# A change to a kernel

A Trainium2 kernel in raw Bass. Each change is traced through the code before it is run; then its result is given, and at the end why.

## The inputs

The reference program's inputs, by name, type and shape:

~~~text
x: float32 [128, 128, 2048]
cond_128: float32 [128, 128]
fside_S_0: float32 [128]
L0_cond_W0: float32 [128, 128]
L0_cond_b0: float32 [128]
L0_cond_W1: float32 [128, 128]
L0_cond_b1: float32 [128]
L0_cond_W2: float32 [128, 8]
L0_cond_b2: float32 [8]
L0_cond_weight: float32 [8, 128, 128, 1]
L0_cond_bias_k: float32 [8, 128]
L1_cond_weight: float32 [128, 32, 9]
L1_cond_c_weight: float32 [128, 128]
L2_cond_W0: float32 [128, 128]
L2_cond_b0: float32 [128]
L2_cond_W1: float32 [128, 128]
L2_cond_b1: float32 [128]
L2_cond_W2: float32 [128, 8]
L2_cond_b2: float32 [8]
L2_cond_weight: float32 [8, 128, 128, 1]
L2_cond_bias_k: float32 [8, 128]
L3_cond_weight: float32 [128, 32, 9]
L3_cond_c_weight: float32 [128, 128]
~~~

## The kernel

This version passes the check below. Parts that the changes do not touch are left out, as marked.

~~~python
import concourse.bass as bass
from concourse import mybir
from contextlib import ExitStack
def build_cond_resid(nc, x, emb_t, mlp_w, mlp_b, w2_in, b2_in, mix_w, mix_b, conv_w, ctx_w, side, consts, scratch, out):
    fp32 = mybir.dt.float32
    f32r = mybir.dt.float32r
    ALU = mybir.AluOpType
    ACT = mybir.ActivationFunctionType
    AX_X = mybir.AxisListType.X
    B, C, T = x.shape
    PAIRS = B // 2
    PH = 4
    G = 4
    CG = C // G
    N = T // PH
    OFF = 3
    K = mix_b.shape[0]
    NL = 4
    Q = 4
    QW = C * C // Q
    QB = QW // N
    HALO = N + 2
    HIGH, LOW = 0, 1
    LOADS = 9
    ctx = ExitStack()
    with ctx:
        def sb(name, shape, dt=fp32):
            return ctx.enter_context(nc.sbuf_tensor(name, shape, dt))
        def sem(name):
            return ctx.enter_context(nc.semaphore(name))
        x_t = sb("x_t", [128, 2, T])
        pw = sb("pw", [128, 2, 2, PH, N], f32r)
        cv = sb("cv", [128, 2, 2, G, HALO], f32r)
        chan = sb("chan", [128, 2, PH, N])
        chan_out = sb("chan_out", [128, PH, 2, N])
        ph_in = {1: sb("ph_in1", [128, G, 2, N]), 3: sb("ph_in3", [128, G, 2, N])}
        out_t = sb("out_t", [128, 2, T])
# ... lines 38 to 41 left out
        bias_table = sb("bias_table", [128, B, NL * G])
        ps = ctx.enter_context(nc.psum_tensor("ps", [128, 8, N], fp32))
        conv_raw = sb("conv_raw", [128, G * OFF * 128])
        consts_sb = sb("consts_sb", [128, 134])
        ident = consts_sb[:, 0:128]
        w_low = consts_sb[:, 128:129]
        a_low = consts_sb[:, 129:130]
        in_quarter = consts_sb[:, 130:134]
        small_sb = sb("small_sb", [128, 64])
        def flat(tile, pattern):
            return tile[:].rearrange(f"lane {pattern} -> lane ({pattern})")
        mix_raw = flat(x_t, "s t")
        mix_high = flat(pw, "s r p n")[:, 0:QW]
        mix_parts = flat(cv, "s r g n")[:, 0:QW]
        room_r = flat(cv, "s r g n")[:, QW:]
        stage = [flat(chan_out, "p s n"), flat(out_t, "s t"), flat(ph_in[1], "g s n"), flat(ph_in[3], "g s n")]
        room = flat(chan, "s p n")
        taken = {id(room): 0, id(room_r): 0, id(small_sb): 0}
        def part_of(where, tile, shape, pattern=None):
            width = 1
            for n in shape[1:]:
                width *= n
            first = taken[id(where)]
            taken[id(where)] += width
            view = tile[0:shape[0], first:first + width]
            names = "abcd"[:len(shape) - 1]
            return view if len(shape) == 2 else view.rearrange(
                f"p ({' '.join(names)}) -> p {' '.join(names)}", **dict(zip(names, shape[1:])))
        emb_sb = part_of(room, room, [128, B])
        mlp_w_sb = part_of(room, room, [128, 4, 128])
        mix_b_sb = part_of(room, room, [K, 2, 128])
        ctx_w_sb = part_of(room, room, [128, 2, G, 128])
        hidden0 = part_of(room, room, [128, 2, B])
        hidden1 = part_of(room, room, [128, 2, B])
        att_rep = part_of(room, room, [128, 2, 128])
        att_t = part_of(room, room, [128, 2, B])
        att_high = part_of(room_r, room_r, [128, 2, B])
        att_parts = part_of(room_r, room_r, [128, 2, B])
        att_q = part_of(room_r, room_r, [128, 2, Q, B])
        small = small_sb[:]
        mlp_b_sb = part_of(small_sb, small, [128, 4])
        w2_sb = part_of(small_sb, small, [128, 2, K])
        b2_sb = part_of(small_sb, small, [128, 2, K])
        side_sb = part_of(small_sb, small, [128, G])
        logits = sb("logits", [128, 2, K])
        expo = sb("expo", [128, 2, K])
        top, neg_max, total, inv = (sb(n, [128, 2]) for n in ("top", "neg_max", "total", "inv"))
        small_in = sem("small_in")
        mix_in = sem("mix_in")
        conv_in = sem("conv_in")
        hid0_mm, ctx_mm, hid1_mm = sem("hid0_mm"), sem("ctx_mm"), sem("hid1_mm")
        logit_mm, att_t_mm, mix_b_mm = sem("logit_mm"), sem("att_t_mm"), sem("mix_b_mm")
        agg_mm = sem("agg_mm")
        hid0_set, hid1_set, expo_set = sem("hid0_set"), sem("hid1_set"), sem("expo_set")
        mix_high_set, conv_high_set = sem("mix_high_set"), sem("conv_high_set")
        agg_act = sem("agg_act")
        dve_chain = sem("dve_chain")
        logits_set, ctx_read, att_set = sem("logits_set"), sem("ctx_read"), sem("att_set")
        att_t_set, att_q_set, mix_b_read = sem("att_t_set"), sem("att_q_set"), sem("mix_b_read")
        mix_set, conv_ident_set, conv_set = sem("mix_set"), sem("conv_ident_set"), sem("conv_set")
        agg_dve = sem("agg_dve")
        agg_set = sem("agg_set")
        zeros_set = sem("zeros_set")
        stored = [sem(f"stored{s}") for s in range(Q)]
        x_in = [sem(f"x_in{s}") for s in range(2)]
        m_in = {l: sem(f"m_in{l}") for l in (0, 2)}
        ph_moved = {l: [sem(f"ph_moved{l}_{g}") for g in range(G)] for l in (1, 3)}
# ... lines 109 to 119 left out
        BACK_ACT = {1: (0, 2), 3: (0,)}
        BACK_DVE = {1: (1, 3), 3: (1, 2, 3)}
        LOW_DVE = {1: (1, 2, 3), 3: (0, 1, 2)}
        LOW_POOL = {1: (0,), 3: (3,)}
        def nth(j, s, k, mine=(0, 1, 2, 3)):
            return len(mine) * (2 * j + s) + mine.index(k) + 1
        def steps(engine, step):
            for i in range(-1, 3):
                step(i, False)
            with engine.Fori(3, PAIRS - 2) as i:
                step(i, True)
            for i in range(PAIRS - 2, PAIRS + 2):
                step(i, False)
        def has(i, inner, lag):
            return inner or 0 <= i - lag < PAIRS
        def bias_col(layer, s, g, p0=0, p1=128):
            return bias[layer][p0:p1, s, g:g + 1]
        block = ctx.enter_context(nc.Block())
        @block.sync
        def _(sp):
            small_loads = ((emb_sb, emb_t), (mlp_w_sb, mlp_w), (mlp_b_sb, mlp_b), (w2_sb, w2_in), (b2_sb, b2_in),
                           (mix_b_sb, mix_b), (ctx_w_sb, ctx_w), (side_sb, side), (consts_sb[:], consts))
            assert len(small_loads) == LOADS
            for dst, src in small_loads:
                sp.dma_start(dst, src).then_inc(small_in, 16)
            sp.dma_start(mix_raw, mix_w[0]).then_inc(mix_in, 16)
            sp.dma_start(conv_raw[:], conv_w[0]).then_inc(conv_in, 16)
            sp.wait_ge(mix_set, 1)
            sp.dma_start(mix_raw, mix_w[1]).then_inc(mix_in, 16)
            sp.wait_ge(conv_set, 1)
            sp.dma_start(conv_raw[:], conv_w[1]).then_inc(conv_in, 16)
            def store_quarter(n):
                sp.wait_ge(agg_set, n + 1)
                sp.dma_start(scratch[n // Q][:, n % Q * QW:(n % Q + 1) * QW], stage[n % Q]).then_inc(stored[n % Q], 16)
            def load_matrices(l, j):
                sp.dma_start(m_raw[l][:], scratch[l // 2][bass.ds(2 * j, 2)].rearrange("s (i o) -> i s o", i=C)).then_inc(m_in[l], 16)
            def load_x(j, s):
                sp.dma_start(x_t[:, s, :], x[2 * j + s]).then_inc(x_in[s], 16)
            for n in range(Q):
                store_quarter(n)
            sp.wait_ge(mix_set, 2)
            for s in range(2):
                load_x(0, s)
            for q in range(Q):
                sp.wait_ge(stored[q], 16)
            load_matrices(0, 0)
            for n in range(Q, 2 * Q):
                store_quarter(n)
            for q in range(Q):
                sp.wait_ge(stored[q], 32)
            load_matrices(2, 0)
            def to_phases(layer, j):
                for g in range(G):
                    for p in range(PH):
                        if g == 0:
                            sp.wait_ge(evac[layer - 1], nth(j, 1, p))
                        sp.dma_start(ph_in[layer][CG * p:CG * (p + 1), g], chan_out[CG * g:CG * (g + 1), p]).then_inc(ph_moved[layer][g], 16)
            def wait_parts(layer, j):
                sp.wait_ge(low_pool[layer], nth(j, 1, LOW_POOL[layer][-1], LOW_POOL[layer]))
                sp.wait_ge(low_dve[layer], nth(j, 1, LOW_DVE[layer][-1], LOW_DVE[layer]))
            def store_out(j, s):
                sp.wait_ge(back_act[3], nth(j, s, BACK_ACT[3][-1], BACK_ACT[3]))
                sp.wait_ge(back_dve[3], nth(j, s, BACK_DVE[3][-1], BACK_DVE[3]))
                sp.dma_start(out[2 * j + s], out_t[:, s, :]).then_inc(out_done[s], 16)
            def step(i, inner):
                if has(i, inner, 0):
                    if inner or i >= 1:
                        wait_parts(1, i - 1)
                    to_phases(1, i)
                if has(i, inner, 2):
                    store_out(i - 2, 0)
                    store_out(i - 2, 1)
                if has(i, inner, 1):
                    if has(i, inner, 2):
                        wait_parts(3, i - 2)
                    to_phases(3, i - 1)
                if inner or 1 <= i < PAIRS:
                    sp.wait_ge(m_set[2], i)
                    load_matrices(2, i)
                if inner or -1 <= i < PAIRS - 2:
                    sp.wait_ge(m_set[0], i + 2)
                    load_matrices(0, i + 2)
                    for s in range(2):
                        sp.wait_ge(low_pool[0], nth(i + 1, s, PH - 1))
                        load_x(i + 2, s)
            steps(sp, step)
            for s in range(2):
                sp.wait_ge(out_done[s], 16 * PAIRS)
        @block.tensor
        def _(pe):
            pe.wait_ge(small_in, 16 * LOADS)
            for l in range(2):
                nc.tensor.matmul(ps[:, l, 0:B], mlp_w_sb[:, 2 * l, :], emb_sb, start=True, stop=True).then_inc(hid0_mm, 1)
            for l in range(2):
                for g in range(G):
# ... lines 215 to 222 left out
            for l in range(2):
                pe.wait_ge(att_set, l + 1)
                nc.tensor.matmul(ps[:, l, 0:B], att_rep[:, l, :], ident, start=True, stop=True).then_inc(att_t_mm, 1)
            for l in range(2):
                pe.wait_ge(att_t_set, l + 1)
                nc.tensor.matmul(ps[:, 4 + l, 0:B], mix_b_sb[:, l, :], att_t[0:K, l, :], start=True, stop=True).then_inc(mix_b_mm, 1)
            pe.wait_ge(att_q_set, 1)
            pe.wait_ge(ctx_read, 2)
            pe.wait_ge(mix_b_read, 2)
            for n in range(2 * Q):
                pe.wait_ge(mix_set, n // Q + 1)
                for m in range(QB):
                    if n > 0:
                        pe.wait_ge((agg_act, agg_dve)[m % 2], (n - 1) * (QB // 2) + m // 2 + 1)
                    nc.tensor.matmul(ps[:, m, :], att_q[:, n // Q, n % Q, :], mix_parts[:, m * N:(m + 1) * N],
                                     start=True, stop=True).then_inc(agg_mm, 1)
            pe.wait_ge(conv_set, 2)
            pe.wait_ge(zeros_set, 1)
            pe.wait_ge(agg_act, Q * QB)
            pe.wait_ge(agg_dve, Q * QB)
            def pointwise(layer, j, s, wait_bank):
                for p in range(PH):
                    pe.wait_ge(low_pool[layer], nth(j, s, p))
                    wait_bank(p)
                    for n, (m, a) in enumerate(((HIGH, HIGH), (HIGH, LOW), (LOW, HIGH))):
                        last = nc.tensor.matmul(ps[:, p, :], m_parts[layer][:, m, s, :], pw[:, s, a, p, :],
                                                start=(n == 0), stop=(n == 2))
                    last.then_inc(mm[layer], 1)
            def convolution(layer, j, s, wait_bank):
                passes = [(w, a, o) for o in range(OFF) for w, a in ((HIGH, HIGH), (HIGH, LOW), (LOW, HIGH))]
                for g in range(G):
                    if g in LOW_DVE[layer]:
                        pe.wait_ge(low_dve[layer], nth(j, s, g, LOW_DVE[layer]))
                    else:
                        pe.wait_ge(low_pool[layer], nth(j, s, g, LOW_POOL[layer]))
                    wait_bank(g)
                    for n, (w, a, o) in enumerate(passes):
                        last = nc.tensor.matmul(ps[:, 4 + g, :], conv_parts[layer][:, w, g, o, :], cv[:, s, a, g, o:o + N],
                                                start=(n == 0), stop=(n == len(passes) - 1))
                    last.then_inc(mm[layer], 1)
            def evacuated(layer, j, s):
                return lambda p: pe.wait_ge(evac[layer], nth(j, s, p))
            def taken_back(layer, j, s):
                def wait(g):
                    if g in BACK_ACT[layer]:
                        pe.wait_ge(back_act[layer], nth(j, s, g, BACK_ACT[layer]))
                    else:
                        pe.wait_ge(back_dve[layer], nth(j, s, g, BACK_DVE[layer]))
                return wait
            def free(k):
                pass
            def step(i, inner):
                now, last, before = has(i, inner, 0), has(i, inner, 1), has(i, inner, 2)
                if now:
                    pe.wait_ge(m_set[0], i + 1)
                    pointwise(0, i, 0, evacuated(2, i - 2, 1) if before else evacuated(0, i - 1, 1) if i else free)
                if before:
                    convolution(3, i - 2, 0, taken_back(1, i - 1, 1) if last else taken_back(3, i - 3, 1))
                if now:
                    pointwise(0, i, 1, evacuated(0, i, 0))
                if before:
                    convolution(3, i - 2, 1, taken_back(3, i - 2, 0))
                if last:
                    pe.wait_ge(m_set[2], i)
                    pointwise(2, i - 1, 0, evacuated(0, i, 1) if now else evacuated(2, i - 2, 1))
                if now:
                    convolution(1, i, 0, taken_back(3, i - 2, 1) if before else taken_back(1, i - 1, 1) if i else free)
                if last:
                    pointwise(2, i - 1, 1, evacuated(2, i - 1, 0))
                if now:
                    convolution(1, i, 1, taken_back(1, i, 0))
            steps(pe, step)
        @block.scalar
        def _(act):
# ... lines 297 to 300 left out
            for l in range(2):
                act.wait_ge(hid1_mm, l + 1)
                nc.scalar.activation(hidden1[:, l, :], ps[:, 4 + l, 0:B], ACT.Gelu,
                                     bias=mlp_b_sb[:, 2 * l + 1:2 * l + 2]).then_inc(hid1_set, 1)
            for l in range(2):
                act.wait_ge(logits_set, l + 1)
                nc.scalar.activation(expo[:, l, :], logits[:, l, :], ACT.Exp, bias=neg_max[:, l:l + 1],
                                     accum_out=total[:, l:l + 1]).then_inc(expo_set, 1)
            for l in range(2):
                act.wait_ge(mix_in, 16 * (l + 1))
                if l:
                    act.wait_ge(mix_set, l)
                nc.scalar.copy(mix_high, mix_raw).then_inc(mix_high_set, 1)
                act.wait_ge(conv_ident_set, l + 1)
                nc.scalar.copy(conv_parts[2 * l + 1][:, HIGH].rearrange("p g o m -> p (g o m)"), conv_raw[:]).then_inc(conv_high_set, 1)
                for n in range(l * Q, (l + 1) * Q):
                    if n >= Q:
                        act.wait_ge(stored[n % Q], 16)
                    for m in range(0, QB, 2):
                        act.wait_ge(agg_mm, n * QB + m + 1)
                        nc.scalar.copy(stage[n % Q][:, m * N:(m + 1) * N], ps[:, m, :]).then_inc(agg_act, 1)
            def wait_moved(layer, j):
                for g in range(G):
                    act.wait_ge(ph_moved[layer][g], 16 * PH * (j + 1))
            def evacuate(layer, j, s):
                if s == 0:
                    act.wait_ge(bias_set[layer], j + 1)
                for p in range(PH):
                    act.wait_ge(mm[layer], nth(j, s, p))
                    nc.scalar.activation(chan_out[:, p, s, :], ps[:, p, :], ACT.Identity,
                                         bias=bias_col(layer, s, 0)).then_inc(evac[layer], 1)
            def back(layer, j, s, g, dst):
                act.wait_ge(mm[layer], nth(j, s, g))
                for p in range(PH):
                    last = nc.scalar.activation(dst[CG * g:CG * (g + 1), p, :], ps[CG * p:CG * (p + 1), 4 + g, :],
                                                ACT.Identity, bias=bias_col(layer, s, g, CG * p, CG * (p + 1)))
                last.then_inc(back_act[layer], 1)
# ... lines 338 to 345 left out
            def step(i, inner):
                out_v = out_t[:].rearrange("c s (n p) -> c s p n", p=PH)
                now, last, before = has(i, inner, 0), has(i, inner, 1), has(i, inner, 2)
                def evac0(s):
                    if now:
                        if s == 0:
                            if before:
                                wait_moved(3, i - 2)
                            elif i == 1:
                                wait_moved(1, 0)
                            else:
                                act.wait_ge(stored[0], 32)
                        evacuate(0, i, s)
                def evac2(s):
                    if last:
# ... lines 361 to 366 left out
                def back3(s, g):
                    if before:
                        if g == BACK_ACT[3][0]:
                            if s == 0:
                                act.wait_ge(bias_set[3], i - 1)
                            if inner or i > 2:
                                act.wait_ge(out_done[s], 16 * (i - 2))
                        back(3, i - 2, s, g, out_v[:, s])
                def back1(s, g):
                    if now:
                        if s == 0 and g == BACK_ACT[1][0]:
                            act.wait_ge(bias_set[1], i + 1)
                        back(1, i, s, g, chan[:, s])
                def chan_high(s, phases):
                    if last:
                        if phases[0] == 0:
                            act.wait_ge(back_act[1], nth(i - 1, s, BACK_ACT[1][-1], BACK_ACT[1]))
                            act.wait_ge(back_dve[1], nth(i - 1, s, BACK_DVE[1][-1], BACK_DVE[1]))
                            if now:
                                act.wait_ge(mm[0], nth(i, s, PH - 1))
                            elif before:
                                act.wait_ge(mm[2], nth(i - 2, s, PH - 1))
# ... lines 389 to 393 left out
                def high3(s, g, lag=2):
                    if has(i, inner, lag):
                        j = i - lag
                        conv_high(3, j, s, g, (1, j + 1) if inner or j + 1 < PAIRS else (3, j - 1))
# ... lines 398 to 404 left out
                high3(1, 1)
                back3(0, 0)
                evac0(1)
                high3(1, 2)
                high3(1, 3)
                if last:
                    matrix_high(2, i - 1)
# ... lines 412 to 429 left out
                back1(1, 0)
                high3(0, 0, lag=1)
                back1(1, 2)
            steps(act, step)
        @block.vector
        def _(dve):
            chained = [0]
# ... lines 437 to 440 left out
            def table(layer, g):
                return bias_table[:, :, layer * G + g]
            dve.wait_ge(small_in, 16 * LOADS)
            conv_raw_v = conv_raw[:].rearrange("p (g o m) -> p g o m", g=G, o=OFF)
            def conv_identity(l):
                dve.wait_ge(conv_in, 16 * (l + 1))
                for g in range(G):
                    last = nc.vector.tensor_tensor(conv_raw_v[:, g, 1, :], conv_raw_v[:, g, 1, :], ident, ALU.add)
                last.then_inc(conv_ident_set, 1)
# ... lines 450 to 477 left out
            for q in range(Q):
                last = nc.vector.tensor_scalar(att_q[:, :, q, :], att_parts.bitcast(fp32), in_quarter[:, q:q + 1], None, ALU.mult)
            last.then_inc(att_q_set, 1)
            for l in range(2):
                dve.wait_ge(mix_b_mm, l + 1)
                for g in range(G):
                    last = nc.vector.tensor_copy(table(2 * l, g), ps[:, 4 + l, 0:B])
                last.then_inc(mix_b_read, 1)
            for l in range(2):
                dve.wait_ge(mix_high_set, l + 1)
                if l:
                    dve.wait_ge(agg_mm, Q * QB)
                nc.vector.scalar_tensor_tensor(out=mix_parts, in0=mix_high.bitcast(fp32), scalar=w_low, in1=mix_raw,
                                               op0=ALU.mult, op1=ALU.add).then_inc(mix_set, 1)
                conv_identity(l)
                dve.wait_ge(conv_high_set, l + 1)
                parts = conv_parts[2 * l + 1]
                nc.vector.tensor_tensor(parts[:, LOW].rearrange("p g o m -> p (g o m)"), conv_raw[:],
                                        parts[:, HIGH].bitcast(fp32).rearrange("p g o m -> p (g o m)"),
                                        ALU.subtract).then_inc(conv_set, 1)
                for n in range(l * Q, (l + 1) * Q):
                    if n >= Q:
                        dve.wait_ge(stored[n % Q], 16)
                    for m in range(1, QB, 2):
                        dve.wait_ge(agg_mm, n * QB + m + 1)
                        nc.vector.tensor_copy(stage[n % Q][:, m * N:(m + 1) * N], ps[:, m, :]).then_inc(agg_dve, 1)
                    dve.wait_ge(agg_act, (n + 1) * (QB // 2))
                    dve.wait_ge(agg_dve, (n + 1) * (QB // 2))
                    first = n % Q * (C // Q)
                    diagonal = stage[n % Q][:, first:first + (C + 1) * (C // Q - 1) + 1:C + 1]
                    nc.vector.tensor_scalar(diagonal, diagonal, 1.0, None, ALU.add).then_inc(agg_set, 1)
            dve.wait_ge(agg_mm, 2 * Q * QB)
            for s in range(2):
                last = nc.vector.memset(cv[:, s, :, :, 0:HALO:HALO - 1].bitcast(fp32), 0.0)
            last.then_inc(zeros_set, 1)
            def back(layer, j, s, g, dst):
                dve.wait_ge(mm[layer], nth(j, s, g))
                for p in range(PH):
                    last = nc.vector.tensor_scalar(dst[CG * g:CG * (g + 1), p, :], ps[CG * p:CG * (p + 1), 4 + g, :],
                                                   bias_col(layer, s, g, CG * p, CG * (p + 1)), None, ALU.add)
                last.then_inc(back_dve[layer], 1)
# ... lines 519 to 529 left out
            def step(i, inner):
                out_v = out_t[:].rearrange("c s (n p) -> c s p n", p=PH)
                now, last, before = has(i, inner, 0), has(i, inner, 1), has(i, inner, 2)
                def back3(s, g):
                    if before:
                        if g == BACK_DVE[3][0]:
                            if s == 0:
                                dve.wait_ge(bias_set[3], i - 1)
                            if inner or i > 2:
                                dve.wait_ge(out_done[s], 16 * (i - 2))
                        back(3, i - 2, s, g, out_v[:, s])
                def back1(s, g):
                    if now:
                        if s == 0 and g == BACK_DVE[1][0]:
                            dve.wait_ge(bias_set[1], i + 1)
                        back(1, i, s, g, chan[:, s])
                def low1(s, g):
                    if now:
                        conv_low(1, i, s, g)
                def low3(s, g, lag=2):
                    if has(i, inner, lag):
                        conv_low(3, i - lag, s, g)
                def x_parts(s):
                    if inner or i + 1 < PAIRS:
                        x_high(i + 1, s, (2, i - 1) if last else (0, i) if i >= 0 else None)
                low3(0, 1)
                low3(0, 2)
                back3(0, 1)
                low3(1, 0)
                back3(0, 2)
                low3(1, 1)
                low3(1, 2)
                back3(0, 3)
                back3(1, 1)
                back3(1, 2)
                low1(0, 1)
                low1(0, 2)
                back3(1, 3)
                low1(0, 3)
                low1(1, 1)
                low1(1, 2)
                low1(1, 3)
                back1(0, 1)
                x_parts(0)
                back1(0, 3)
                x_parts(1)
                back1(1, 1)
                low3(0, 0, lag=1)
                back1(1, 3)
            steps(dve, step)
        @block.gpsimd
        def _(pool):
            pool.wait_ge(mix_b_read, 2)
            def set_bias(layer, j, first):
                if not first:
                    if layer % 2:
                        pool.wait_ge(back_act[layer], nth(j - 1, 1, BACK_ACT[layer][-1], BACK_ACT[layer]))
                        pool.wait_ge(back_dve[layer], nth(j - 1, 1, BACK_DVE[layer][-1], BACK_DVE[layer]))
                    else:
                        pool.wait_ge(evac[layer], nth(j - 1, 1, PH - 1))
                nc.gpsimd.tensor_copy(bias[layer][:], bias_table[:, bass.ds(2 * j, 2), layer * G:(layer + 1) * G]).then_inc(bias_set[layer], 1)
# ... lines 591 to 594 left out
            def pointwise_low(layer, j, s, src, phases=range(PH)):
                for p in phases:
                    pool.wait_ge(high_set[layer][s], 4 * j + p + 1)
                    nc.gpsimd.tensor_tensor(pw[:, s, LOW, p, :], src[:, p, :], pw[:, s, HIGH, p, :].bitcast(fp32),
                                            ALU.subtract).then_inc(low_pool[layer], 1)
# ... lines 600 to 604 left out
            def step(i, inner):
# ... lines 606 to 628 left out
                    set_bias(3, i - 1, not inner and i == 1)
                if inner or i + 1 < PAIRS:
                    pointwise_low(0, i + 1, 0, xv[:, 0])
                    set_bias(0, i + 1, i < 0 if not inner else False)
                    pointwise_low(0, i + 1, 1, xv[:, 1])
            steps(pool, step)
def kernel(x, cond_128, fside_S_0, **weights):
    import numpy as np
    import concourse.bacc as bacc
    from concourse.bass_utils import run_bass_kernel_spmd
    dense, conv = ("L0_cond_", "L2_cond_"), ("L1_cond_", "L3_cond_")
    w = {name: np.asarray(a) for name, a in weights.items()}
    x, cond, side = np.asarray(x), np.asarray(cond_128), np.asarray(fside_S_0)
    B, C, T = x.shape
    K = w["L0_cond_bias_k"].shape[0]
    G, PH, OFF, Q = 4, 4, 3, 4
    CG = C // G
    TAPS = w["L1_cond_weight"].shape[2]
    HALF = TAPS // 2
    def by_phases(a):
        a = a.reshape(*a.shape[:-1], G, 1, CG)
        return np.broadcast_to(a, (*a.shape[:-2], PH, CG)).reshape(*a.shape[:-2], PH * CG)
# ... lines 651 to 661 left out
    copy = part % 32 // K
    consts = np.zeros((128, 134), np.float32)
# ... lines 664 to 667 left out
    def mixing(a):
        a = a[..., 0].transpose(0, 2, 1).reshape(K, Q, 1, C * C // Q).transpose(1, 2, 0, 3)
        return np.broadcast_to(a, (Q, 32 // K, K, C * C // Q)).reshape(128, C * C // Q)
    arrays = {
        "x": x,
        "emb_t": cond.T,
        "mlp_w": np.stack([w[p + n] for p in dense for n in ("W0", "W1")], axis=1),
        "mlp_b": np.stack([w[p + n] for p in dense for n in ("b0", "b1")], axis=1),
        "w2_in": np.stack([w[p + "W2"] for p in dense], axis=1),
        "b2_in": np.broadcast_to(np.stack([w[p + "b2"] for p in dense]), (128, 2, K)),
        "mix_w": np.stack([mixing(w[p + "weight"]) for p in dense]),
        "mix_b": np.stack([w[p + "bias_k"] for p in dense], axis=1),
        "conv_w": np.stack([toeplitz(w[p + "weight"]) for p in conv]),
        "ctx_w": np.stack([by_phases(w[p + "c_weight"].T) for p in conv], axis=1),
        "side": by_phases(side).T,
        "consts": consts,
    }
    arrays = {name: np.ascontiguousarray(a) for name, a in arrays.items()}
    nc = bacc.Bacc("TRN2", target_bir_lowering=False, num_devices=1)
    aps = {name: nc.dram_tensor(name, a.shape, mybir.dt.from_np(a.dtype), kind="ExternalInput").ap()
           for name, a in arrays.items()}
    scratch = nc.dram_tensor("mixed", (2, B, C * C), mybir.dt.float32, kind="Internal").ap()
    out = nc.dram_tensor("out", (B, C, T), mybir.dt.float32, kind="ExternalOutput").ap()
    build_cond_resid(nc, scratch=scratch, out=out, **aps)
# ... lines 692 to 694 left out
~~~

## The check

Each version is built for the chip and then run in the instruction-level simulator with its race detector on. The run must end, and the outputs must be finite and agree with the reference within bounds. A version can fail by a data race, a semaphore race, a deadlock, NaN or inf, wrong values, a read of memory that it has not written, or a refusal by the build. The simulator fills memory that was never written with NaN and refuses most reads of bytes that still belong to an earlier tile. The race detector takes semaphore waits and drains, with what follows from them, as order. Queue order serves between TensorE's matmuls and transposes, except in the row-tile case below; on another engine it does not order a compute instruction's write after an earlier compute instruction's read, whatever the distance. It also counts as data races, when nothing orders them, two engines on one PSUM bank and 32-partition quadrant, reads included; two matmuls from different row tiles of one tiling mode into one bank and quadrant; and two Pool instructions in which different Q7 cores both read or both write the same 16 partitions, the cores being counted from each operand's start partition. A wait on an engine's compute instruction covers its earlier compute instructions. Most reads of SBUF or PSUM bytes last written under another tensor's name are refused, padding included.

## Change 1, to the kernel above

~~~diff
--- before.py
+++ after.py
@@ -1,7 +1,7 @@
 import concourse.bass as bass
 from concourse import mybir
 from contextlib import ExitStack
-def build_cond_resid(nc, x, emb_t, mlp_w, mlp_b, w2_in, b2_in, mix_w, mix_b, conv_w, ctx_w, side, consts, scratch, out):
+def build_cond_resid(nc, x, small, mix_w, mix_b, conv_w, consts, scratch, out):
     fp32 = mybir.dt.float32
     f32r = mybir.dt.float32r
     ALU = mybir.AluOpType
@@ -15,13 +15,15 @@
     N = T // PH
     OFF = 3
     K = mix_b.shape[0]
+    SMALL = small.shape[1]
     NL = 4
     Q = 4
     QW = C * C // Q
     QB = QW // N
     HALO = N + 2
     HIGH, LOW = 0, 1
-    LOADS = 9
+    LOADS = 3
+    CHUNKS = 4
     ctx = ExitStack()
     with ctx:
         def sb(name, shape, dt=fp32):
@@ -47,47 +49,48 @@
         w_low = consts_sb[:, 128:129]
         a_low = consts_sb[:, 129:130]
         in_quarter = consts_sb[:, 130:134]
-        small_sb = sb("small_sb", [128, 64])
         def flat(tile, pattern):
             return tile[:].rearrange(f"lane {pattern} -> lane ({pattern})")
-        mix_raw = flat(x_t, "s t")
+        mix_raw = [flat(out_t, "s t"), flat(ph_in[3], "g s n")]
         mix_high = flat(pw, "s r p n")[:, 0:QW]
         mix_parts = flat(cv, "s r g n")[:, 0:QW]
         room_r = flat(cv, "s r g n")[:, QW:]
-        stage = [flat(chan_out, "p s n"), flat(out_t, "s t"), flat(ph_in[1], "g s n"), flat(ph_in[3], "g s n")]
         room = flat(chan, "s p n")
-        taken = {id(room): 0, id(room_r): 0, id(small_sb): 0}
-        def part_of(where, tile, shape, pattern=None):
+        CHAN_OUT, PH_IN1, OUT_T, CHAN, PH_IN3 = range(5)
+        stage = [flat(chan_out, "p s n"), flat(ph_in[1], "g s n"), flat(out_t, "s t"), room, flat(ph_in[3], "g s n")]
+        SLOT = (CHAN_OUT, PH_IN1, CHAN, OUT_T, CHAN, PH_IN3, OUT_T, PH_IN3)
+        taken = {"room": 0, "room_r": 0}
+        def part_of(name, shape):
             width = 1
             for n in shape[1:]:
                 width *= n
-            first = taken[id(where)]
-            taken[id(where)] += width
-            view = tile[0:shape[0], first:first + width]
+            first = taken[name]
+            taken[name] += width
+            view = (room if name == "room" else room_r)[0:shape[0], first:first + width]
             names = "abcd"[:len(shape) - 1]
             return view if len(shape) == 2 else view.rearrange(
                 f"p ({' '.join(names)}) -> p {' '.join(names)}", **dict(zip(names, shape[1:])))
-        emb_sb = part_of(room, room, [128, B])
-        mlp_w_sb = part_of(room, room, [128, 4, 128])
-        mix_b_sb = part_of(room, room, [K, 2, 128])
-        ctx_w_sb = part_of(room, room, [128, 2, G, 128])
-        hidden0 = part_of(room, room, [128, 2, B])
-        hidden1 = part_of(room, room, [128, 2, B])
-        att_rep = part_of(room, room, [128, 2, 128])
-        att_t = part_of(room, room, [128, 2, B])
-        att_high = part_of(room_r, room_r, [128, 2, B])
-        att_parts = part_of(room_r, room_r, [128, 2, B])
-        att_q = part_of(room_r, room_r, [128, 2, Q, B])
-        small = small_sb[:]
-        mlp_b_sb = part_of(small_sb, small, [128, 4])
-        w2_sb = part_of(small_sb, small, [128, 2, K])
-        b2_sb = part_of(small_sb, small, [128, 2, K])
-        side_sb = part_of(small_sb, small, [128, G])
+        emb_sb = part_of("room", [128, B])
+        mlp_w_sb = part_of("room", [128, 4, 128])
+        ctx_w_sb = part_of("room", [128, 2, G, 128])
+        mlp_b_sb = part_of("room", [128, 4])
+        w2_sb = part_of("room", [128, 2, K])
+        b2_sb = part_of("room", [128, 2, K])
+        side_sb = part_of("room", [128, G])
+        assert taken["room"] == SMALL
+        mix_b_sb = part_of("room", [K, 2, 128])
+        hidden0 = part_of("room", [128, 2, B])
+        hidden1 = part_of("room", [128, 2, B])
+        att_rep = part_of("room", [128, 2, 128])
+        att_t = part_of("room", [128, 2, B])
+        att_high = part_of("room_r", [128, 2, B])
+        att_parts = part_of("room_r", [128, 2, B])
+        att_q = part_of("room_r", [128, 2, Q, B])
         logits = sb("logits", [128, 2, K])
         expo = sb("expo", [128, 2, K])
         top, neg_max, total, inv = (sb(n, [128, 2]) for n in ("top", "neg_max", "total", "inv"))
         small_in = sem("small_in")
-        mix_in = sem("mix_in")
+        mix_in = [sem(f"mix_in{l}") for l in range(2)]
         conv_in = sem("conv_in")
         hid0_mm, ctx_mm, hid1_mm = sem("hid0_mm"), sem("ctx_mm"), sem("hid1_mm")
         logit_mm, att_t_mm, mix_b_mm = sem("logit_mm"), sem("att_t_mm"), sem("mix_b_mm")
@@ -102,7 +105,7 @@
         agg_dve = sem("agg_dve")
         agg_set = sem("agg_set")
         zeros_set = sem("zeros_set")
-        stored = [sem(f"stored{s}") for s in range(Q)]
+        stored = [sem(f"stored{s}") for s in range(len(stage))]
         x_in = [sem(f"x_in{s}") for s in range(2)]
         m_in = {l: sem(f"m_in{l}") for l in (0, 2)}
         ph_moved = {l: [sem(f"ph_moved{l}_{g}") for g in range(G)] for l in (1, 3)}
@@ -124,7 +127,7 @@
         def nth(j, s, k, mine=(0, 1, 2, 3)):
             return len(mine) * (2 * j + s) + mine.index(k) + 1
         def steps(engine, step):
-            for i in range(-1, 3):
+            for i in range(3):
                 step(i, False)
             with engine.Fori(3, PAIRS - 2) as i:
                 step(i, True)
@@ -134,40 +137,33 @@
             return inner or 0 <= i - lag < PAIRS
         def bias_col(layer, s, g, p0=0, p1=128):
             return bias[layer][p0:p1, s, g:g + 1]
+        def uses(n):
+            return SLOT[:n].count(SLOT[n])
         block = ctx.enter_context(nc.Block())
         @block.sync
         def _(sp):
-            small_loads = ((emb_sb, emb_t), (mlp_w_sb, mlp_w), (mlp_b_sb, mlp_b), (w2_sb, w2_in), (b2_sb, b2_in),
-                           (mix_b_sb, mix_b), (ctx_w_sb, ctx_w), (side_sb, side), (consts_sb[:], consts))
-            assert len(small_loads) == LOADS
-            for dst, src in small_loads:
-                sp.dma_start(dst, src).then_inc(small_in, 16)
-            sp.dma_start(mix_raw, mix_w[0]).then_inc(mix_in, 16)
+            sp.dma_start(room[:, 0:SMALL], small).then_inc(small_in, 16)
+            sp.dma_start(consts_sb[:], consts).then_inc(small_in, 16)
+            sp.dma_start(mix_b_sb, mix_b).then_inc(small_in, 16)
+            sp.dma_start(mix_raw[0], mix_w[0]).then_inc(mix_in[0], 16)
             sp.dma_start(conv_raw[:], conv_w[0]).then_inc(conv_in, 16)
-            sp.wait_ge(mix_set, 1)
-            sp.dma_start(mix_raw, mix_w[1]).then_inc(mix_in, 16)
-            sp.wait_ge(conv_set, 1)
-            sp.dma_start(conv_raw[:], conv_w[1]).then_inc(conv_in, 16)
+            sp.dma_start(mix_raw[1], mix_w[1]).then_inc(mix_in[1], 16)
             def store_quarter(n):
                 sp.wait_ge(agg_set, n + 1)
-                sp.dma_start(scratch[n // Q][:, n % Q * QW:(n % Q + 1) * QW], stage[n % Q]).then_inc(stored[n % Q], 16)
+                sp.dma_start(scratch[n // Q][:, n % Q * QW:(n % Q + 1) * QW], stage[SLOT[n]]).then_inc(stored[SLOT[n]], 16)
             def load_matrices(l, j):
                 sp.dma_start(m_raw[l][:], scratch[l // 2][bass.ds(2 * j, 2)].rearrange("s (i o) -> i s o", i=C)).then_inc(m_in[l], 16)
             def load_x(j, s):
                 sp.dma_start(x_t[:, s, :], x[2 * j + s]).then_inc(x_in[s], 16)
+            for s in range(2):
+                load_x(0, s)
             for n in range(Q):
                 store_quarter(n)
-            sp.wait_ge(mix_set, 2)
-            for s in range(2):
-                load_x(0, s)
-            for q in range(Q):
-                sp.wait_ge(stored[q], 16)
+            for n in range(Q):
+                sp.wait_ge(stored[SLOT[n]], 16 * (uses(n) + 1))
             load_matrices(0, 0)
-            for n in range(Q, 2 * Q):
+            for n in (4, 5):
                 store_quarter(n)
-            for q in range(Q):
-                sp.wait_ge(stored[q], 32)
-            load_matrices(2, 0)
             def to_phases(layer, j):
                 for g in range(G):
                     for p in range(PH):
@@ -186,6 +182,15 @@
                     if inner or i >= 1:
                         wait_parts(1, i - 1)
                     to_phases(1, i)
+                if not inner and i == 0:
+                    step(-1, False)
+                    sp.wait_ge(conv_set, 1)
+                    sp.dma_start(conv_raw[:], conv_w[1]).then_inc(conv_in, 16)
+                    for n in (6, 7):
+                        store_quarter(n)
+                    for n in range(Q, 2 * Q):
+                        sp.wait_ge(stored[SLOT[n]], 16 * (uses(n) + 1))
+                    load_matrices(2, 0)
                 if has(i, inner, 2):
                     store_out(i - 2, 0)
                     store_out(i - 2, 1)
@@ -229,17 +234,19 @@
             pe.wait_ge(att_q_set, 1)
             pe.wait_ge(ctx_read, 2)
             pe.wait_ge(mix_b_read, 2)
-            for n in range(2 * Q):
-                pe.wait_ge(mix_set, n // Q + 1)
+            def mixed_out(n):
+                return lambda m: pe.wait_ge((agg_act, agg_dve)[m % 2], n * (QB // 2) + m // 2 + 1)
+            def mix_quarter(n, wait_bank):
                 for m in range(QB):
-                    if n > 0:
-                        pe.wait_ge((agg_act, agg_dve)[m % 2], (n - 1) * (QB // 2) + m // 2 + 1)
+                    if m % (QB // CHUNKS) == 0:
+                        pe.wait_ge(mix_set, n // Q * CHUNKS + m // (QB // CHUNKS) + 1)
+                    wait_bank(m)
                     nc.tensor.matmul(ps[:, m, :], att_q[:, n // Q, n % Q, :], mix_parts[:, m * N:(m + 1) * N],
                                      start=True, stop=True).then_inc(agg_mm, 1)
-            pe.wait_ge(conv_set, 2)
-            pe.wait_ge(zeros_set, 1)
-            pe.wait_ge(agg_act, Q * QB)
-            pe.wait_ge(agg_dve, Q * QB)
+            def free(k):
+                pass
+            for n in range(2 * Q - 1):
+                mix_quarter(n, mixed_out(n - 1) if n else free)
             def pointwise(layer, j, s, wait_bank):
                 for p in range(PH):
                     pe.wait_ge(low_pool[layer], nth(j, s, p))
@@ -269,17 +276,24 @@
                     else:
                         pe.wait_ge(back_dve[layer], nth(j, s, g, BACK_DVE[layer]))
                 return wait
-            def free(k):
-                pass
             def step(i, inner):
                 now, last, before = has(i, inner, 0), has(i, inner, 1), has(i, inner, 2)
                 if now:
                     pe.wait_ge(m_set[0], i + 1)
-                    pointwise(0, i, 0, evacuated(2, i - 2, 1) if before else evacuated(0, i - 1, 1) if i else free)
+                    pointwise(0, i, 0, evacuated(2, i - 2, 1) if before else evacuated(0, i - 1, 1) if i else mixed_out(2 * Q - 2))
+                if not inner and i == 2:
+                    pe.wait_ge(conv_set, 2)
                 if before:
                     convolution(3, i - 2, 0, taken_back(1, i - 1, 1) if last else taken_back(3, i - 3, 1))
                 if now:
                     pointwise(0, i, 1, evacuated(0, i, 0))
+                if not inner and i == 0:
+                    last_mixed, evac_0 = mixed_out(2 * Q - 2), evacuated(0, 0, 1)
+                    mix_quarter(2 * Q - 1, lambda m: (evac_0 if m < PH else last_mixed)(m))
+                    pe.wait_ge(conv_set, 1)
+                    pe.wait_ge(zeros_set, 1)
+                    for m in range(QB):
+                        mixed_out(2 * Q - 1)(m)
                 if before:
                     convolution(3, i - 2, 1, taken_back(3, i - 2, 0))
                 if last:
@@ -306,19 +320,37 @@
                 act.wait_ge(logits_set, l + 1)
                 nc.scalar.activation(expo[:, l, :], logits[:, l, :], ACT.Exp, bias=neg_max[:, l:l + 1],
                                      accum_out=total[:, l:l + 1]).then_inc(expo_set, 1)
-            for l in range(2):
-                act.wait_ge(mix_in, 16 * (l + 1))
+            def table(layer, g):
+                return bias_table[:, :, layer * G + g]
+            def mix_high_part(l):
+                act.wait_ge(mix_in[l], 16)
                 if l:
-                    act.wait_ge(mix_set, l)
-                nc.scalar.copy(mix_high, mix_raw).then_inc(mix_high_set, 1)
+                    act.wait_ge(mix_set, CHUNKS)
+                nc.scalar.copy(mix_high, mix_raw[l]).then_inc(mix_high_set, 1)
+            def conv_high_part(l):
                 act.wait_ge(conv_ident_set, l + 1)
                 nc.scalar.copy(conv_parts[2 * l + 1][:, HIGH].rearrange("p g o m -> p (g o m)"), conv_raw[:]).then_inc(conv_high_set, 1)
-                for n in range(l * Q, (l + 1) * Q):
-                    if n >= Q:
-                        act.wait_ge(stored[n % Q], 16)
-                    for m in range(0, QB, 2):
-                        act.wait_ge(agg_mm, n * QB + m + 1)
-                        nc.scalar.copy(stage[n % Q][:, m * N:(m + 1) * N], ps[:, m, :]).then_inc(agg_act, 1)
+            def copy_quarter(n):
+                if uses(n):
+                    act.wait_ge(stored[SLOT[n]], 16 * uses(n))
+                for m in range(0, QB, 2):
+                    act.wait_ge(agg_mm, n * QB + m + 1)
+                    nc.scalar.copy(stage[SLOT[n]][:, m * N:(m + 1) * N], ps[:, m, :]).then_inc(agg_act, 1)
+            mix_high_part(0)
+            for l in range(2):
+                act.wait_ge(mix_b_mm, l + 1)
+                for g in range(G):
+                    last = nc.scalar.copy(table(2 * l, g), ps[:, 4 + l, 0:B])
+                last.then_inc(mix_b_read, 1)
+            copy_quarter(0)
+            conv_high_part(0)
+            copy_quarter(1)
+            mix_high_part(1)
+            copy_quarter(2)
+            copy_quarter(3)
+            copy_quarter(4)
+            copy_quarter(5)
+            copy_quarter(6)
             def wait_moved(layer, j):
                 for g in range(G):
                     act.wait_ge(ph_moved[layer][g], 16 * PH * (j + 1))
@@ -354,7 +386,7 @@
                             elif i == 1:
                                 wait_moved(1, 0)
                             else:
-                                act.wait_ge(stored[0], 32)
+                                act.wait_ge(stored[CHAN_OUT], 16)
                         evacuate(0, i, s)
                 def evac2(s):
                     if last:
@@ -369,6 +401,8 @@
                         if g == BACK_ACT[3][0]:
                             if s == 0:
                                 act.wait_ge(bias_set[3], i - 1)
+                                if not inner and i == 2:
+                                    act.wait_ge(stored[OUT_T], 32)
                             if inner or i > 2:
                                 act.wait_ge(out_done[s], 16 * (i - 2))
                         back(3, i - 2, s, g, out_v[:, s])
@@ -376,6 +410,8 @@
                     if now:
                         if s == 0 and g == BACK_ACT[1][0]:
                             act.wait_ge(bias_set[1], i + 1)
+                            if not inner and i == 0:
+                                act.wait_ge(stored[CHAN], 32)
                         back(1, i, s, g, chan[:, s])
                 def chan_high(s, phases):
                     if last:
@@ -405,6 +441,9 @@
                 high3(1, 1)
                 back3(0, 0)
                 evac0(1)
+                if not inner and i == 0:
+                    copy_quarter(2 * Q - 1)
+                    act.wait_ge(agg_mm, 2 * Q * QB)
                 high3(1, 2)
                 high3(1, 3)
                 if last:
@@ -430,6 +469,9 @@
                 back1(1, 0)
                 high3(0, 0, lag=1)
                 back1(1, 2)
+                if not inner and i == 0:
+                    conv_high_part(1)
+            step(-1, False)
             steps(act, step)
         @block.vector
         def _(dve):
@@ -478,38 +520,36 @@
             for q in range(Q):
                 last = nc.vector.tensor_scalar(att_q[:, :, q, :], att_parts.bitcast(fp32), in_quarter[:, q:q + 1], None, ALU.mult)
             last.then_inc(att_q_set, 1)
-            for l in range(2):
-                dve.wait_ge(mix_b_mm, l + 1)
-                for g in range(G):
-                    last = nc.vector.tensor_copy(table(2 * l, g), ps[:, 4 + l, 0:B])
-                last.then_inc(mix_b_read, 1)
-            for l in range(2):
+            def mixing_parts(l):
                 dve.wait_ge(mix_high_set, l + 1)
-                if l:
-                    dve.wait_ge(agg_mm, Q * QB)
-                nc.vector.scalar_tensor_tensor(out=mix_parts, in0=mix_high.bitcast(fp32), scalar=w_low, in1=mix_raw,
-                                               op0=ALU.mult, op1=ALU.add).then_inc(mix_set, 1)
-                conv_identity(l)
+                for c in range(CHUNKS):
+                    if l:
+                        dve.wait_ge(agg_mm, (Q - 1) * QB + (c + 1) * (QB // CHUNKS))
+                    chunk = slice(c * (QW // CHUNKS), (c + 1) * (QW // CHUNKS))
+                    nc.vector.scalar_tensor_tensor(out=mix_parts[:, chunk], in0=mix_high[:, chunk].bitcast(fp32), scalar=w_low,
+                                                   in1=mix_raw[l][:, chunk], op0=ALU.mult, op1=ALU.add).then_inc(mix_set, 1)
+            def conv_low_part(l):
                 dve.wait_ge(conv_high_set, l + 1)
                 parts = conv_parts[2 * l + 1]
                 nc.vector.tensor_tensor(parts[:, LOW].rearrange("p g o m -> p (g o m)"), conv_raw[:],
                                         parts[:, HIGH].bitcast(fp32).rearrange("p g o m -> p (g o m)"),
                                         ALU.subtract).then_inc(conv_set, 1)
-                for n in range(l * Q, (l + 1) * Q):
-                    if n >= Q:
-                        dve.wait_ge(stored[n % Q], 16)
-                    for m in range(1, QB, 2):
-                        dve.wait_ge(agg_mm, n * QB + m + 1)
-                        nc.vector.tensor_copy(stage[n % Q][:, m * N:(m + 1) * N], ps[:, m, :]).then_inc(agg_dve, 1)
-                    dve.wait_ge(agg_act, (n + 1) * (QB // 2))
-                    dve.wait_ge(agg_dve, (n + 1) * (QB // 2))
-                    first = n % Q * (C // Q)
-                    diagonal = stage[n % Q][:, first:first + (C + 1) * (C // Q - 1) + 1:C + 1]
-                    nc.vector.tensor_scalar(diagonal, diagonal, 1.0, None, ALU.add).then_inc(agg_set, 1)
-            dve.wait_ge(agg_mm, 2 * Q * QB)
-            for s in range(2):
-                last = nc.vector.memset(cv[:, s, :, :, 0:HALO:HALO - 1].bitcast(fp32), 0.0)
-            last.then_inc(zeros_set, 1)
+            def copy_quarter(n):
+                if uses(n):
+                    dve.wait_ge(stored[SLOT[n]], 16 * uses(n))
+                for m in range(1, QB, 2):
+                    dve.wait_ge(agg_mm, n * QB + m + 1)
+                    nc.vector.tensor_copy(stage[SLOT[n]][:, m * N:(m + 1) * N], ps[:, m, :]).then_inc(agg_dve, 1)
+                dve.wait_ge(agg_act, (n + 1) * (QB // 2))
+                dve.wait_ge(agg_dve, (n + 1) * (QB // 2))
+                first = n % Q * (C // Q)
+                diagonal = stage[SLOT[n]][:, first:first + (C + 1) * (C // Q - 1) + 1:C + 1]
+                nc.vector.tensor_scalar(diagonal, diagonal, 1.0, None, ALU.add).then_inc(agg_set, 1)
+            def zeros_beside_phases():
+                dve.wait_ge(agg_mm, 2 * Q * QB)
+                for s in range(2):
+                    last = nc.vector.memset(cv[:, s, :, :, 0:HALO:HALO - 1].bitcast(fp32), 0.0)
+                last.then_inc(zeros_set, 1)
             def back(layer, j, s, g, dst):
                 dve.wait_ge(mm[layer], nth(j, s, g))
                 for p in range(PH):
@@ -535,6 +575,8 @@
                         if g == BACK_DVE[3][0]:
                             if s == 0:
                                 dve.wait_ge(bias_set[3], i - 1)
+                                if not inner and i == 2:
+                                    dve.wait_ge(stored[OUT_T], 32)
                             if inner or i > 2:
                                 dve.wait_ge(out_done[s], 16 * (i - 2))
                         back(3, i - 2, s, g, out_v[:, s])
@@ -542,6 +584,8 @@
                     if now:
                         if s == 0 and g == BACK_DVE[1][0]:
                             dve.wait_ge(bias_set[1], i + 1)
+                            if not inner and i == 0:
+                                dve.wait_ge(stored[CHAN], 32)
                         back(1, i, s, g, chan[:, s])
                 def low1(s, g):
                     if now:
@@ -552,6 +596,9 @@
                 def x_parts(s):
                     if inner or i + 1 < PAIRS:
                         x_high(i + 1, s, (2, i - 1) if last else (0, i) if i >= 0 else None)
+                if not inner and i == 0:
+                    copy_quarter(2 * Q - 1)
+                    zeros_beside_phases()
                 low3(0, 1)
                 low3(0, 2)
                 back3(0, 1)
@@ -576,6 +623,22 @@
                 back1(1, 1)
                 low3(0, 0, lag=1)
                 back1(1, 3)
+                if not inner and i == 0:
+                    conv_identity(1)
+                    conv_low_part(1)
+            mixing_parts(0)
+            copy_quarter(0)
+            conv_identity(0)
+            copy_quarter(1)
+            conv_low_part(0)
+            copy_quarter(2)
+            copy_quarter(3)
+            mixing_parts(1)
+            dve.wait_ge(mix_set, 2 * CHUNKS)
+            step(-1, False)
+            copy_quarter(4)
+            copy_quarter(5)
+            copy_quarter(6)
             steps(dve, step)
         @block.gpsimd
         def _(pool):
@@ -629,8 +692,13 @@
                     set_bias(3, i - 1, not inner and i == 1)
                 if inner or i + 1 < PAIRS:
                     pointwise_low(0, i + 1, 0, xv[:, 0])
-                    set_bias(0, i + 1, i < 0 if not inner else False)
+                    set_bias(0, i + 1, False)
                     pointwise_low(0, i + 1, 1, xv[:, 1])
+            xv = x_t[:].rearrange("c s (n p) -> c s p n", p=PH)
+            pointwise_low(0, 0, 0, xv[:, 0])
+            matrix_low(0, 0)
+            set_bias(0, 0, True)
+            pointwise_low(0, 0, 1, xv[:, 1])
             steps(pool, step)
 def kernel(x, cond_128, fside_S_0, **weights):
     import numpy as np
@@ -668,18 +736,21 @@
     def mixing(a):
         a = a[..., 0].transpose(0, 2, 1).reshape(K, Q, 1, C * C // Q).transpose(1, 2, 0, 3)
         return np.broadcast_to(a, (Q, 32 // K, K, C * C // Q)).reshape(128, C * C // Q)
+    small = [
+        cond.T,
+        np.stack([w[p + n] for p in dense for n in ("W0", "W1")], axis=1),
+        np.stack([by_phases(w[p + "c_weight"].T) for p in conv], axis=1),
+        np.stack([w[p + n] for p in dense for n in ("b0", "b1")], axis=1),
+        np.stack([w[p + "W2"] for p in dense], axis=1),
+        np.broadcast_to(np.stack([w[p + "b2"] for p in dense]), (128, 2, K)),
+        by_phases(side).T,
+    ]
     arrays = {
         "x": x,
-        "emb_t": cond.T,
-        "mlp_w": np.stack([w[p + n] for p in dense for n in ("W0", "W1")], axis=1),
-        "mlp_b": np.stack([w[p + n] for p in dense for n in ("b0", "b1")], axis=1),
-        "w2_in": np.stack([w[p + "W2"] for p in dense], axis=1),
-        "b2_in": np.broadcast_to(np.stack([w[p + "b2"] for p in dense]), (128, 2, K)),
+        "small": np.concatenate([a.reshape(128, -1) for a in small], axis=1),
         "mix_w": np.stack([mixing(w[p + "weight"]) for p in dense]),
         "mix_b": np.stack([w[p + "bias_k"] for p in dense], axis=1),
         "conv_w": np.stack([toeplitz(w[p + "weight"]) for p in conv]),
-        "ctx_w": np.stack([by_phases(w[p + "c_weight"].T) for p in conv], axis=1),
-        "side": by_phases(side).T,
         "consts": consts,
     }
     arrays = {name: np.ascontiguousarray(a) for name, a in arrays.items()}
~~~

### Trace

1. The hunks in order.
- Signature: seven small arrays become one `small`; `mix_b` and `consts` stay separate. `LOADS` goes from 9 to 3 and `CHUNKS` is 4.
- Views: `mix_raw` becomes two views (`out_t`, `ph_in[3]`). `stage` has five slots, with `room` (= `chan`) among them. `SLOT` maps quarters to slots, and the small operands move into `room`.
- Semaphores: `mix_in` becomes two, `stored` becomes five.
- `steps` starts at 0, so each engine places trip -1 itself.
- SP: all first loads go out at once; stores 6 and 7, the second `conv_w` load and `load_matrices(2, 0)` move inside step 0.
- PE: quarters 0 to 6 come before the steps, quarter 7 in step 0.
- ACT: takes over the `mix_b` table copies and reorders its quarter copies.
- DVE: mixing in four chunks, also reordered.
- Pool: an explicit prelude.
- Host: concatenation.

2. Sizes. `ps` is [128, 8, N], and `att_rep` against the 128-wide `ident` writes `ps[:, l, 0:B]`, so B = 128. With C = 128, QW = 4096. `mix_raw` formerly filled `x_t` (2T), so T = 2048, N = 512, QB = 8. Each of the five stages holds 4096 columns. `room` needs 128+512+1024+4+4K+4, then 256+256+256+256+256, about 2952+4K, under 4096. `room_r` has 8224-4096 = 4128 against 12B = 1536. Both fit.

3. Does `small` line up with its views? Host order is emb, W0/W1, ctx, b, W2, b2, side. The views are taken in that order and `assert taken["room"] == SMALL` guards the width. Each piece is reshaped to 128 rows in the same inner order as the view. `mix_b_sb` lies after SMALL and has its own DMA. Three DMAs give 48 = `16 * LOADS`.

4. Slot reuse. uses(n) for n = 0..7 is 0,0,0,0,1,0,1,1. Quarter 2 overwrites `room`, where the small operands sat. Who still reads them? PE's reads precede its quarter 0 in order. DVE's are before `att_q_set`, which PE waited on. ACT's `hidden1` write and `mlp_b` reads lead to `hid1_set` and so to the attention. Both copiers wait `agg_mm` at 17 or more, which follows all of that.

5. Quarter 3 writes `out_t`, which is `mix_raw[0]`. Its readers are the ACT copy and the four DVE chunks. PE quarter 0 waits `mix_set` 4 at m = 6, so `agg_mm` past 24 covers them. Quarter 5 writes `ph_in[3]` = `mix_raw[1]`; PE quarter 4 reached `mix_set` 8 first. Ordered.

6. Chunked mixing, l = 1. Chunk c waits `agg_mm` at 24+2(c+1) = 26, 28, 30, 32. Those are quarter 3's matmuls on columns m = 2c, 2c+1, the last readers of that chunk. PE for n = 4 waits 4 + m//2 + 1, matching. ACT rewrites `mix_high` only after `mix_set` 4, when the l = 0 chunks have read it.

7. Does x_high(0) in DVE's `step(-1, False)` write `pw` too early? `mix_high` is the whole of `pw[:, 0]`. `dve.wait_ge(mix_set, 2 * CHUNKS)` stands directly before that call and completes the chunk reads. Pool's LOW writes wait `high_set`, which comes later on DVE. `x_t` no longer stages anything, so loading it at once overwrites nothing.

8. Startup waits between ACT and DVE. ACT: high 0, table, q0, conv_high 0, q1, high 1, q2... DVE: mixing 0, q0, ident 0, q1, conv_low 0, q2, q3, mixing 1. conv_high 0 needs ident 0, which needs only ACT's q0. q1 on DVE needs `agg_act` 8, after conv_high 0. mixing 1 needs high 1, which precedes ACT's q2. No cycle appears.

9. Step 0. SP has stored 0..3, waited for them, loaded m(0,0) and issued stores 4 and 5. q4 needs `stored[CHAN]` 16 and q6 `stored[OUT_T]` 16, both already waited by SP. PE's pointwise(0,0,0) waits `mixed_out(6)` for banks 0..3. pointwise(0,0,1) waits evac s=0. Quarter 7 waits evac s=1 on banks 0..3 and `mixed_out(6)` on 4..7. ACT performs `evac0(1)` before `copy_quarter(7)`; DVE blocks on q7 at its step start, but the x_high(0) PE needs was issued in trip -1. q7 needs `stored[PH_IN3]` 16, from store 5, already issued.

10. SP within step 0: `to_phases(1, 0)` needs evac(0,0,1) only. The inner `step(-1)` needs `m_set[0]` 1 and `low_pool[0]`, both from Pool's prelude, which depends on ACT's and DVE's trip -1. The layer-0 load for pair 1 thus follows `to_phases`. The position of ACT's matrix_high for layer 0 is partly left out; nothing printed places it before `evac0(1)`. Then `conv_set` 1, stores 6 and 7, and waits 32, 16, 32, 32. Store 7 cannot be issued before DVE saw `stored[PH_IN3]` 16, so the shared semaphore is not ambiguous.

11. Could `cv` be overwritten while quarter 7 reads `mix_parts` and `att_q`? ACT has `act.wait_ge(agg_mm, 2 * Q * QB)` after its q7, before conv highs that need `ph_moved`. DVE's memset has the same wait, ahead of low1. Pool's conv lows follow ACT's highs (conv_low itself is left out). PE waits `zeros_set` and all `mixed_out(7)` before convolution(1,0,0).

12. Stages handed to the steady loop. `chan_out`: `stored[CHAN_OUT]` 16 before evacuate. `ph_in[1]`: SP waited its store. `chan`: both back1 paths wait `stored[CHAN]` 32. `out_t`: both back3 paths wait `stored[OUT_T]` 32 at i = 2. `ph_in[3]`: SP waits 32 in step 0, before `to_phases(3, 0)` in step 1. Each is covered.

13. Second `conv_raw`: loaded after `conv_set` 1, which follows both readers. ident 1, high 1 and low 1 run at the end of step 0; PE waits `conv_set` 2 at i = 2, the first layer-3 convolution. `conv_in` 32 cannot be reached early, as load 2 is issued after load 1 was consumed.

14. `mix_b_read` now comes from ACT. Does Pool's set_bias for odd layers lose its order against DVE's table writes? Pool's `pointwise_low(0, 0, 0)` waits `high_set` from DVE's x_high, and a wait on an engine's compute instruction covers its earlier compute instructions; odd tables are read later. set_bias(0,0) reads only ACT's columns, after `mix_b_read` 2. PE's quarter 0 also waits `mix_b_read` 2 before banks 4 and 5.

15. Bank and operand legality. ACT reads PSUM and writes SBUF, which the Trainium skill's PSUM page allows. ACT takes even banks and DVE odd ones, each behind `agg_mm`. New operands are slices of tensors already used this way, and there are two extra semaphores.

16. Weighing. No fault was found on the printed lines. The riskiest new access is writing `cv` beside quarter 7, closed by the `agg_mm` 64 waits on ACT and DVE; next is `pw` at x_high(0), closed by `mix_set` 8. Remaining doubt lies in the unseen order within ACT's step. The forecast is a pass.

Verdict before the run: it passes the check (chance of passing: 83 in 100).

### Result

The version passed the check.

## Why change 1 passed

A near version failed with a data race:

~~~text
RaceCondition: Single-core race (core 0)
WRITE(pw) without proper synchronization with prior op READ(pw) which is DVE instruction #64, but this WRITE is only synchronized with DVE instructions through #62.
Prior Instruction I-3572 : DVE TensorScalarPtr wait:S[agg_mm]>=26 out=[dt.float32r@cv_set:[[8224, 128], [1, 1024]]] in=[dt.float32@pw_set:[[8192, 128], [1, 1024]], dt.float32@consts_sb_set+128:[[134, 128], [1, 1]], dt.float32@ph_in3_set:[[4096, 128], [1, 1024]]] op0=AluOpType.mult reverse0=False op1=AluOpType.add reverse1=False apply_transpose=False is_tensor_scalar_addr=False is_scalar_tensor_tensor=True is_tensor_tensor_scan=False negate_second_output=False  update:S[mix_set]++1
[cut]
~~~

From that version to this one (the hunks that bear on the fault; 16 others are left out):

~~~diff
--- before.py
+++ after.py
@@ -631,9 +635,8 @@
             copy_quarter(3)
             mixing_parts(1)
+            dve.wait_ge(mix_set, 2 * CHUNKS)
             step(-1, False)
             copy_quarter(4)
-            conv_identity(1)
             copy_quarter(5)
-            conv_low_part(1)
             copy_quarter(6)
             steps(dve, step)
~~~

The place where the near version broke is the hand-over of `pw` from staging to the pair loop. `mix_high` is the first 4096 columns of `pw`, which is the whole of `pw[:, 0]`. `mixing_parts(1)` reads it in four chunks, and `step(-1, False)` follows at once on DVE.

The near version called the two back to back. Its message names a read of `pw` by DVE #64: 1024 columns, `wait:S[agg_mm]>=26`. That is chunk 0 of `mixing_parts(1)`, since (4-1)*8+2 = 26. A later write of `pw` was ordered only through #62. The message is cut before the writer; it is likely the `x_high` write of trip -1 on DVE, whose body is left out.

The deciding rule is the check's: outside TensorE, queue order does not order a compute instruction's write after an earlier compute instruction's read. This version puts `dve.wait_ge(mix_set, 2 * CHUNKS)` between the calls. Each chunk increments `mix_set` once, so 8 is reached only when all eight chunk instructions are complete.

The Trainium skill's VectorE page measures a stale same-engine read after a write, not this write after a read. Harm on a chip from the near version is unclear and not run.

The trace in hindsight. Step 7 decided it: it asked whether trip -1 writes `pw` too early and closed that with the `mix_set` 8 wait, the line the near version lacked. Step 16 placed this access second, behind `cv` beside quarter 7, for which no failing run is shown.

One false phrase, in step 8: ident 0 "needs only ACT's q0". `conv_identity(0)` also waits `conv_in` at 16 and follows DVE's own `copy_quarter(0)`. No cycle follows from this. Step 1's "each engine places trip -1 itself" is also too wide: PE places none, as trip -1 has no work there, and Pool has it written out as the prelude.

Step 10 on `matrix_high`, step 11 on the conv parts, and the `x_high` writes in steps 7 and 14 rested on left-out lines. The pass settles those doubts for the simulator only.

To carry over. When a buffer's last staging reads and its first loop write come to stand next to each other on VectorE, look for a semaphore wait or an explicit drain that covers every one of those reads; under this check queue order does not order the write after them.
